# A change to a kernel

A Trainium2 kernel in raw Bass. Each change is traced through the code before it is run; then its result is given, and at the end why.

## The inputs

From the reference program:

~~~python
kernel_name = 'mk_adj_preln_d1_adj_r2_fe6a57'
_drawn_inputs = setup_inputs
def setup_inputs(seed: int=0):
    np.random.seed(seed)
    _w = jnp.asarray
    def _rec_inputs():
        import jax
        import jax.numpy as jnp
        _gk = jax.random.key(seed)
        x = -1.003e-05 + 0.01 * jax.random.normal(jax.random.fold_in(_gk, 1), (8192, 128), jnp.float32)
        _w = (1.0 + jnp.arange(8192, dtype=jnp.float32)) ** (-0.5)
        _w = _w / _w.mean()
        _pij = jnp.clip(0.00195312 * _w[:, None] * _w[None, :], 0.0, 1.0)
        _a = jax.random.uniform(jax.random.fold_in(_gk, 2), (8192, 8192)) < _pij
        adj = _a.astype(jnp.int32)
        return (x, adj)
    x, adj = _rec_inputs()
    def _L0_gnn_setup():
        import jax, jax.numpy as jnp
        import numpy as np
        EPS = 1e-07
        MAX_NORM = 1.0 - 0.001
        ALPHA = 0.2
        NEG_INF = -9000000000000000.0
        def _proj(x, max_norm=MAX_NORM):
            norm = jnp.clip(jnp.linalg.norm(x, axis=-1, keepdims=True), EPS)
            return jnp.where(norm > max_norm, x / norm * max_norm, x)
        def _logmap0(x):
            norm = jnp.clip(jnp.linalg.norm(x, axis=-1, keepdims=True), EPS, 1.0 - EPS)
            return jnp.arctanh(norm) * x / norm
        def _expmap0(v):
            norm = jnp.clip(jnp.linalg.norm(v, axis=-1, keepdims=True), EPS)
            return jnp.tanh(norm) * v / norm
        key = jax.random.key(seed)
        k1, k2, k3 = jax.random.split(key, 3)
        N, D = (6144, 128)
        x = jax.random.normal(k1, (N, D), dtype=jnp.float32) * 0.01
        adj = jax.random.randint(k2, (N, N), 0, 2, dtype=jnp.int32)
        a = jax.random.normal(k3, (2 * D, 1), dtype=jnp.float32) * 0.2
        a = _proj(a, 0.9)
        return {'x': x, 'adj': adj, 'a': a}
    _L0_gnn_all = _L0_gnn_setup()
    _L0_gnn_in = {k: v for k, v in _L0_gnn_all.items() if k in ('a',)}
    del _L0_gnn_all
    return {'x': x, 'adj': adj, 'L0_gnn_a': _L0_gnn_in['a']}
def setup_inputs(seed=0):
    import zlib
    import numpy as np
    out = dict(_drawn_inputs(seed))
    spreads = {}
    factors = {}
    for name, (base, spread) in spreads.items():
        noise = np.random.default_rng([zlib.crc32(name.encode()), seed]).standard_normal(out[name].shape)
        drawn = base * np.exp(spread * noise) if base else spread * noise
        out[name] = jnp.asarray(drawn.astype(out[name].dtype))
    for name, factor in factors.items():
        out[name] = (out[name] * factor).astype(out[name].dtype)
    return out
~~~

## The kernel

This version passes the check below.

~~~python
from contextlib import ExitStack
import concourse.bass as bass
from concourse import mybir
ALU = mybir.AluOpType
ACT = mybir.ActivationFunctionType
AX_X = mybir.AxisListType.X
F32 = mybir.dt.float32
BF16 = mybir.dt.bfloat16
I32 = mybir.dt.int32
RMAX = bass.bass_isa.ReduceOp.max
P = 128
def gat_kernel(nc: bass.Bass, x: bass.AP, adj: bass.AP, att: bass.AP, out: bass.AP,
               a8_dram: bass.AP, brow_dram: bass.AP):
    N, D = x.shape
    NT = N // P
    R = 4
    BLK = R * P
    NB = N // BLK
    QW = 2048
    NQ = N // QW
    SQ = QW // P
    ST = N // P
    DV = D + 1
    SLOPE = 0.2
    UP = 1.0 - SLOPE
    LN_EPS = 1e-5
    EPS = 1e-7
    NMAX = 1.0 - 2.0 ** -23
    MAX_NORM = 1.0 - 0.001
    BSC = 2.0 ** -24
    MARGIN = 80.0
    CH = 8
    NCH = NT // CH
    LAG = 1
    QRING = 6
    D_OF_16 = (0, 3)
    T_OF_16 = (5, 8, 11, 13)
    V_OF_16 = D_OF_16 + T_OF_16
    TC = len(T_OF_16)
    MC = (SQ - TC) * P
    BANKS, AHEAD = 5, 4
    LEAD_A, LEAD_D = 2, 4
    BY_DVE = 2 * R
    SQUARES_AT, TANH_AT, SCALED_AT = 9, 45, 54
    CONSTANTS = (0.5, 1.5)
    C_HALF, C_3HALF = range(2)
    ROOT_MAGIC = 0x5F3759DF
    TINY = 1e-30
    assert NB * BLK == N and D == P and SQ == 16 and ST == NQ * SQ
    with ExitStack() as ctx:
        def sb(name, shape, dt=F32):
            return ctx.enter_context(nc.sbuf_tensor(name, shape, dt))
        def psum(name, shape, dt=F32):
            return ctx.enter_context(nc.psum_tensor(name, shape, dt))
        def sem(name):
            return ctx.enter_context(nc.semaphore(name))
        s_sb = sb("s_sb", [P, QRING * R * QW], BF16)
        v = sb("v", [P, NT, DV])
        sc = sb("sc", [P, R * TC * P], BF16)
        mt = sb("mt", [P, 2, R * TC, P], BF16)
        brow = sb("brow", [P, N], BF16)
        junk = sb("junk", [P, QW], BF16)
        a8row = sb("a8row", [P, 2 * BLK])
        t_sb = sb("t_sb", [P, 3, BLK])
        p_sb = sb("p_sb", [P, 4, BLK])
        diag = sb("diag", [P, 2 * BLK], BF16)
        flag = sb("flag", [P, 2, R])
        musum = sb("musum", [P, DV])
        ident = sb("ident", [P, P])
        identb = sb("identb", [P, P], BF16)
        ones = sb("ones", [P, P])
        half = sb("half", [P, 1])
        avec = sb("avec", [P, 2])
        bns = sb("bns", [P, NT, 6])
        st = sb("st", [P, 16, NT])
        a8 = sb("a8", [P, NT])
        nb8 = sb("nb8", [P, NT])
        bias = sb("bias", [P, NT])
        rbias = sb("rbias", [P, NT])
        pbias = sb("pbias", [P, NT])
        mx = sb("mx", [P, 4])
        mxg = sb("mxg", [P, 4])
        glob = sb("glob", [P, 6])
        tr_a = sb("tr_a", [NT, P])
        bcol = sb("bcol", [P, NT], BF16)
        pm = sb("pm", [P, R, NQ])
        rs = sb("rs", [P, 6, R])
        acc_sb = sb("acc_sb", [P, R, DV])
        con = sb("con", [P, 2, R])
        xb = sb("xb", [P, R, D])
        ob = sb("ob", [P, R, D])
        fs = sb("fs", [P, 12, R])
        sq = sb("sq", [P, R, D])
        aoff = st[:, 5, :]
        u_t = s_sb[:, NQ * R * QW:QRING * R * QW].bitcast(F32)
        junk_p = p_sb[:, 0:2, :].rearrange("p k c -> p (k c)").bitcast(BF16)
        bnu = ob.rearrange("p r d -> p (r d)")[:, 0:6 * NT].rearrange("p (t k) -> p t k", k=6)
        mb = [psum(f"mb{i}", [P, 512]) for i in range(BANKS)]
        acc = psum("acc", [P, 3 * 512])
        ab_ps = acc[:, 0:2 * NT].rearrange("p (t k) -> p t k", k=2)
        mu_ps = acc[:, 512:512 + DV]
        tr_ps = acc[:, 1024:1024 + P]
        x_in = [sem(f"x_in{i}") for i in range(NCH)]
        a_in = sem("a_in")
        adj_in = [sem(f"adj_in{i}") for i in range(QRING * R)]
        scaled = sem("scaled")
        mt_in = [sem(f"mt_in{i}") for i in range(2)]
        consts = sem("consts")
        v_ones = sem("v_ones")
        mean_ok = sem("mean_ok")
        stats_ok = sem("stats_ok")
        sqrt_ok = sem("sqrt_ok")
        relu_act = sem("relu_act")
        norm_ok = sem("norm_ok")
        ut_ps = sem("ut_ps")
        ut_sb = sem("ut_sb")
        ab_ok = sem("ab_ok")
        log_in = sem("log_in")
        log_ok = sem("log_ok")
        fac_ok = sem("fac_ok")
        v_act = sem("v_act")
        mu_ok = sem("mu_ok")
        mu_out = sem("mu_out")
        mx_ok = sem("mx_ok")
        mxg_ok = sem("mxg_ok")
        rows_in = sem("rows_in")
        rows_ps = sem("rows_ps")
        rows_sb = sem("rows_sb")
        rows_out = sem("rows_out")
        brow_ps = sem("brow_ps")
        brow_sb = sem("brow_sb")
        a8_in = [sem(f"a8_in{p}") for p in range(2)]
        dve_c = sem("dve_c")
        pool_c = sem("pool_c")
        signs = sem("signs")
        signs_act = sem("signs_act")
        rowmax = sem("rowmax")
        diag_ok = sem("diag_ok")
        flag_ok = sem("flag_ok")
        bits_ok = sem("bits_ok")
        masked = sem("masked")
        t_ok = sem("t_ok")
        score_ok = sem("score_ok")
        summed = sem("summed")
        exp_ok = sem("exp_ok")
        pv_ok = sem("pv_ok")
        first_ok = sem("first_ok")
        acc_out = sem("acc_out")
        sq_ok = sem("sq_ok")
        seed_ok = sem("seed_ok")
        root_ok = sem("root_ok")
        inv_ok = sem("inv_ok")
        gain_ok = sem("gain_ok")
        tanh_in = sem("tanh_in")
        tanh_ok = sem("tanh_ok")
        xb_in = sem("xb_in")
        ob_mul = sem("ob_mul")
        ob_ok = sem("ob_ok")
        last_ok = sem("last_ok")
        out_ok = sem("out_ok")
        x_view = x.rearrange("(t p) d -> p t d", p=P)
        block = ctx.enter_context(nc.Block())
        def mask_at(quarter, r, n=1):
            c = (quarter % QRING * R + r) * QW
            return s_sb[:, c:c + n * QW]
        def vd(t):
            return v[:, t, 0:D]
        def bank_of(b, pair):
            return (2 * b + pair) % 3 * 512
        def is_d(g):
            return g % 16 in D_OF_16
        def is_t(g):
            return g % 16 in T_OF_16
        def is_v(g):
            return g % 16 in V_OF_16
        def tile_of(g):
            k = g % 16
            if is_t(g):
                return SQ - TC + T_OF_16.index(k)
            return k - sum(t < k for t in T_OF_16)
        def col_of(g):
            return g % ST // SQ * SQ + tile_of(g)
        def upto(g, steps):
            return g // 16 * len(steps) + sum(k < g % 16 for k in steps)
        def d_upto(g):
            return upto(g, D_OF_16)
        def v_upto(g):
            return upto(g, V_OF_16)
        def v_at(n):
            return n // len(V_OF_16) * 16 + V_OF_16[n % len(V_OF_16)]
        def a_upto(g):
            return g - v_upto(g)
        def m_upto(g):
            return g - upto(g, T_OF_16)
        def bank(g):
            return mb[m_upto(g) % BANKS]
        def bank_before(g):
            n = m_upto(g) - BANKS
            per = 16 - TC
            return n // per * 16 + [k for k in range(16) if k not in T_OF_16][n % per]
        def wait_mask(engine, item):
            if item < BY_DVE:
                engine.wait_ge(signs, item // 2 + 1)
            elif item < NQ * R:
                engine.wait_ge(signs_act, item - BY_DVE + 1)
            else:
                engine.wait_ge(signs, (item - NQ * R + BY_DVE) // 2 + 1)
        def wait_entries(engine, item):
            q = item // R
            engine.wait_ge(adj_in[item % (QRING * R)], 16 * (q // QRING + 1))
        @block.sync
        def _(sp):
            for c in range(NCH):
                sp.dma_start(v[:, c * CH:(c + 1) * CH, 0:D],
                             x_view[:, c * CH:(c + 1) * CH, :]).then_inc(x_in[c], 16)
                if c == 0:
                    for k in range(2):
                        sp.dma_start(avec[:, k:k + 1], att[k * P:(k + 1) * P, :]).then_inc(a_in, 16)
            sp.wait_ge(rows_sb, 1)
            sp.dma_start(a8_dram.rearrange("(t p) -> t p", p=P), tr_a[:, :]).then_inc(rows_out, 16)
            sp.wait_ge(rows_out, 16)
            sp.dma_start(a8row[:, 0:BLK], a8_dram[0:BLK].partition_broadcast(P)).then_inc(a8_in[0], 16)
            def scores(b):
                if b != 1:
                    sp.wait_ge(t_ok, v_upto((b - 1) * ST))
                    sp.wait_ge(score_ok, a_upto((b - 1) * ST))
                sp.dma_start(a8row[:, b % 2 * BLK:b % 2 * BLK + BLK],
                             a8_dram[b * BLK:b * BLK + BLK].partition_broadcast(P)).then_inc(a8_in[b % 2], 16)
            def rows(t, b):
                return t[b * BLK:b * BLK + BLK, :].rearrange("(r p) d -> p r d", p=P)
            def store(b):
                sp.wait_ge(ob_ok, 16 * (b + 1))
                sp.dma_start(rows(out, b), ob[:, :, :]).then_inc(out_ok, 16)
            def transpose(q):
                sp.wait_ge(scaled, q + 1)
                if q >= 2:
                    sp.wait_ge(t_ok, v_upto((q - 1) * SQ))
                sp.dma_start_transpose(mt[:, q % 2, :, :], sc[:, :]).then_inc(mt_in[q % 2], 16)
            scores(1)
            transpose(0)
            for b in range(NB):
                transpose(b * NQ + 1)
                if 0 < b < NB - 1:
                    scores(b + 1)
                transpose(b * NQ + 2)
                transpose(b * NQ + 3)
                if b + 1 < NB:
                    transpose(b * NQ + 4)
                else:
                    sp.dma_start(xb[:, :, :], rows(x, b)).then_inc(xb_in, 16)
                if b > 0:
                    store(b - 1)
            for pair in range(2):
                sp.wait_ge(last_ok, pair + 1)
                rows_of = slice((NB - 1) * BLK + 2 * pair * P, (NB - 1) * BLK + (2 * pair + 2) * P)
                sp.dma_start(out[rows_of, :].rearrange("(r p) d -> p r d", p=P), ob[:, 2 * pair:2 * pair + 2, :]
                             ).then_inc(out_ok, 16)
            sp.wait_ge(out_ok, 16 * (NB + 1))
        @block.gpsimd
        def _(pool):
            G = nc.gpsimd
            G.memset(ident[:, :], 0.0).then_inc(pool_c, 1)
            G.memset(ones[:, :], 1.0)
            G.memset(half[:, :], 0.5)
            pool.wait_ge(pool_c, 1)
            G.affine_select(out=ident[:, :], in_=ident[:, :], compare_op=ALU.not_equal, fill=1.0,
                            base=0, pattern=[[-1, P]], channel_multiplier=1).then_inc(pool_c, 1)
            pool.wait_ge(pool_c, 2)
            G.tensor_copy(identb[:, :], ident[:, :]).then_inc(consts, 1)
            G.memset(v[:, :, D:DV], 1.0).then_inc(v_ones, 1)
            for c, value in enumerate(CONSTANTS):
                last = G.memset(con[:, c, :], value)
            last.then_inc(pool_c, 1)
            pool.wait_ge(pool_c, 3)
            links = [3]
            def chain(ins):
                links[0] += 1
                ins.then_inc(pool_c, 1)
                pool.wait_ge(pool_c, links[0])
            def load(q):
                if q >= NB * NQ:
                    return
                b, k = q // NQ, q % NQ
                if q >= QRING:
                    pool.wait_ge(masked, d_upto((q - QRING + 1) * SQ))
                    pool.wait_ge(summed, a_upto((q - QRING + 1) * SQ))
                    pool.wait_ge(mt_in[(q - QRING + 1) % 2], 16 * ((q - QRING + 1) // 2 + 1))
                for r in range(R):
                    G.dma_start(mask_at(q, r), adj[b * BLK + r * P:b * BLK + (r + 1) * P, k * QW:(k + 1) * QW]
                                ).then_inc(adj_in[(q * R + r) % (QRING * R)], 16)
            def root(done):
                y, w = fs[:, 4, :], fs[:, 3, :]
                pool.wait_ge(seed_ok, done)
                chain(G.tensor_tensor(fs[:, 1, :], fs[:, 2, :], con[:, C_HALF, :], ALU.mult))
                for k in range(3):
                    chain(G.tensor_tensor(w, y, y, ALU.mult))
                    chain(G.tensor_tensor(w, w, fs[:, 1, :], ALU.mult))
                    chain(G.tensor_tensor(w, con[:, C_3HALF, :], w, ALU.subtract))
                    chain(G.tensor_tensor(y, y, w, ALU.mult))
                G.tensor_tensor(fs[:, 5, :], fs[:, 2, :], y, ALU.mult).then_inc(root_ok, 1)
            def add_x(done):
                pool.wait_ge(ob_mul, R * done)
                G.dma_start(ob[:, :, :], x[(done - 1) * BLK:done * BLK, :].rearrange("(r p) d -> p r d", p=P),
                            accum_op=ALU.add).then_inc(ob_ok, 16)
            pool.wait_ge(x_in[4], 16)
            for q in range(NQ):
                load(q)
            pool.wait_ge(mx_ok, 1)
            G.partition_all_reduce(mxg[:, 0:3], mx[:, 0:3], P, RMAX).then_inc(mxg_ok, 1)
            pool.wait_ge(ab_ok, 1)
            for q in range(NQ, QRING):
                load(q)
            chain(G.tensor_tensor(fs[:, 1, :], con[:, C_HALF, :], con[:, C_HALF, :], ALU.mult))
            for b in range(NB):
                if b > 0:
                    load(b * NQ + 5)
                load(b * NQ + 6)
                load(b * NQ + 7)
                if b > 0:
                    root(b)
                load(b * NQ + 8)
                if b > 0:
                    add_x(b)
        @block.scalar
        def _(act):
            def sign(item):
                wait_entries(act, item)
                of = mask_at(item // R, item % R)
                nc.scalar.activation(of, of, ACT.Sign).then_inc(signs_act, 1)
            def score(g):
                b, j = g // ST, col_of(g)
                act.wait_ge(a8_in[b % 2], b // 2 * 16 + 16)
                if m_upto(g) < BANKS:
                    act.wait_ge(bits_ok, 1)
                elif is_d(bank_before(g)):
                    act.wait_ge(t_ok, v_upto(bank_before(g) + 1))
                else:
                    act.wait_ge(exp_ok, bank_before(g) + 1)
                nc.scalar.activation(bank(g)[:, :], a8row[:, b % 2 * BLK:b % 2 * BLK + BLK], ACT.Relu,
                                     bias=rbias[:, j:j + 1]).then_inc(score_ok, 1)
            def exp_step(g):
                j = col_of(g)
                if is_v(g):
                    act.wait_ge(t_ok, v_upto(g + 1))
                    source, offset = t_sb[:, v_upto(g) % 3, :], bias[:, j:j + 1]
                else:
                    act.wait_ge(summed, a_upto(g + 1))
                    source, offset = bank(g)[:, :], pbias[:, j:j + 1]
                if g >= 4:
                    act.wait_ge(pv_ok, g - 3)
                nc.scalar.activation(p_sb[:, g % 4, :], source, ACT.Exp, bias=offset).then_inc(exp_ok, 1)
            def square(done, r):
                act.wait_ge(acc_out, 2 * done)
                nc.scalar.activation(sq[:, r, :], acc_sb[:, r, 0:D], ACT.Square, accum_out=fs[:, 11, r:r + 1]
                                     ).then_inc(sq_ok, 1)
            def scaled_sum(done, r):
                act.wait_ge(gain_ok, done)
                if done > 1:
                    act.wait_ge(out_ok, 16 * (done - 1))
                nc.scalar.activation(ob[:, r, :], acc_sb[:, r, 0:D], ACT.Copy, scale=fs[:, 10, r:r + 1]
                                     ).then_inc(ob_mul, 1)
            def tanh(done):
                act.wait_ge(tanh_in, done)
                nc.scalar.activation(fs[:, 7, :], fs[:, 6, :], ACT.Tanh).then_inc(tanh_ok, 1)
            def act_block(b):
                for j in range(ST):
                    g = b * ST + j
                    if b > 0 and SQUARES_AT <= j < SQUARES_AT + R:
                        square(b, j - SQUARES_AT)
                    if b > 0 and j == TANH_AT:
                        tanh(b)
                    if b > 0 and SCALED_AT <= j < SCALED_AT + R:
                        scaled_sum(b, j - SCALED_AT)
                    exp_step(g)
                    if g + AHEAD < NB * ST and not is_v(g + AHEAD):
                        score(g + AHEAD)
            def tile_copy(g):
                act.wait_ge(ut_ps, g + 1)
                nc.scalar.activation(u_t[:, g * 512:(g + 1) * 512], mb[g % 4][:, :], ACT.Copy).then_inc(ut_sb, 1)
            act.wait_ge(consts, 1)
            nc.scalar.activation(glob[:, 5:6], half[:, 0:1], ACT.Sqrt).then_inc(sqrt_ok, 1)
            for c in range(NCH + 1):
                for t in range(c * CH, min((c + 1) * CH, NT)):
                    if t == c * CH:
                        act.wait_ge(mean_ok, c + 1)
                    nc.scalar.activation(vd(t), vd(t), ACT.Relu, bias=st[:, 6, t:t + 1]).then_inc(relu_act, 1)
                if c == NCH:
                    act.wait_ge(stats_ok, 1)
                    nc.scalar.activation(st[:, 4, :], st[:, 3, :], ACT.Sqrt).then_inc(sqrt_ok, 1)
                    act.wait_ge(norm_ok, 1)
                    nc.scalar.activation(st[:, 8, :], st[:, 7, :], ACT.Sqrt).then_inc(sqrt_ok, 1)
                for g in range(max(2 * c - 3, 0), 2 * c - 1):
                    if c == NCH and g == 2 * c - 2:
                        act.wait_ge(log_in, 1)
                        nc.scalar.activation(st[:, 11, :], st[:, 10, :], ACT.Ln).then_inc(log_ok, 1)
                    tile_copy(g)
            tile_copy(NT // 4 - 1)
            for item in range(BY_DVE, BY_DVE + 2):
                sign(item)
            act.wait_ge(rows_ps, 1)
            nc.scalar.activation(tr_a[:, :], tr_ps[0:NT, 0:P], ACT.Copy).then_inc(rows_sb, 1)
            for n in range(NT // 4):
                act.wait_ge(brow_ps, n + 1)
                nc.scalar.activation(brow[:, n * 4 * P:(n + 1) * 4 * P], mb[n % 4][:, :], ACT.Copy
                                     ).then_inc(brow_sb, 1)
                if n % 4 == 3:
                    sign(BY_DVE + 2 + n // 4)
            for item in range(BY_DVE + 6, NQ * R):
                sign(item)
            for t in range(NT):
                nc.scalar.activation(vd(t), vd(t), ACT.Copy, scale=st[:, 13, t:t + 1]).then_inc(v_act, 1)
            for g in range(AHEAD):
                if not is_v(g):
                    score(g)
            for b in range(NB):
                act_block(b)
            tanh(NB)
        @block.vector
        def _(dve):
            links = [0]
            def link(ins):
                links[0] += 1
                ins.then_inc(dve_c, 1)
                dve.wait_ge(dve_c, links[0])
            V = nc.vector
            def make_mask(item):
                if item >= NB * NQ * R:
                    return
                wait_entries(dve, item)
                wait_entries(dve, item + 1)
                of = mask_at(item // R, item % R, 2)
                V.tensor_scalar(of, of, 1.0, None, ALU.min).then_inc(signs, 1)
            for c in range(NCH + 1):
                cs = slice(c * CH, (c + 1) * CH)
                if c < NCH:
                    dve.wait_ge(x_in[c], 16)
                    for t in range(c * CH, (c + 1) * CH):
                        last = V.bn_stats(bns[:, t, :], vd(t))
                    link(last)
                    link(V.tensor_tensor(st[:, 0, cs], bns[:, cs, 1], bns[:, cs, 4], ALU.add))
                    V.tensor_scalar(st[:, 6, cs], st[:, 0, cs], -0.5, None, ALU.mult).then_inc(mean_ok, 1)
                else:
                    link(V.tensor_tensor(st[:, 1, :], bns[:, :, 1], bns[:, :, 4], ALU.subtract))
                    link(V.tensor_tensor(st[:, 2, :], bns[:, :, 2], bns[:, :, 5], ALU.add))
                    link(V.tensor_tensor(st[:, 1, :], st[:, 1, :], st[:, 1, :], ALU.mult))
                    link(V.tensor_scalar(st[:, 2, :], st[:, 2, :], 1.0 / D, LN_EPS, ALU.mult, ALU.add))
                    V.scalar_tensor_tensor(st[:, 3, :], st[:, 1, :], 0.25, st[:, 2, :], ALU.mult, ALU.add
                                           ).then_inc(stats_ok, 1)
                if c > 0:
                    if c >= NCH - 1:
                        make_mask(2 * (c - NCH + 1))
                    for t in range((c - 1) * CH, c * CH):
                        if t % 4 == 0:
                            dve.wait_ge(relu_act, t + 4)
                        last = V.bn_stats(bnu[:, t, :], vd(t))
            link(last)
            link(V.tensor_tensor(st[:, 0, :], bnu[:, :, 1], bnu[:, :, 1], ALU.mult))
            link(V.tensor_tensor(st[:, 1, :], bnu[:, :, 4], bnu[:, :, 4], ALU.mult))
            link(V.tensor_tensor(st[:, 2, :], bnu[:, :, 2], bnu[:, :, 5], ALU.add))
            link(V.tensor_tensor(st[:, 0, :], st[:, 0, :], st[:, 1, :], ALU.add))
            V.scalar_tensor_tensor(st[:, 7, :], st[:, 0, :], D / 2.0, st[:, 2, :], ALU.mult, ALU.add
                                   ).then_inc(norm_ok, 1)
            dve.wait_ge(sqrt_ok, 2)
            link(V.reciprocal(st[:, 5, :], st[:, 4, :]))
            dve.wait_ge(sqrt_ok, 3)
            link(V.tensor_tensor(st[:, 8, :], st[:, 8, :], st[:, 5, :], ALU.mult))
            link(V.tensor_scalar(st[:, 8, :], st[:, 8, :], EPS, NMAX, ALU.max, ALU.min))
            link(V.tensor_scalar(st[:, 9, :], st[:, 8, :], -1.0, 1.0, ALU.mult, ALU.add))
            link(V.reciprocal(st[:, 9, :], st[:, 9, :]))
            V.scalar_tensor_tensor(st[:, 10, :], st[:, 8, :], 1.0, st[:, 9, :], ALU.add, ALU.mult
                                   ).then_inc(log_in, 1)
            link(V.tensor_tensor(st[:, 12, :], st[:, 8, :], st[:, 8, :], ALU.mult))
            link(V.tensor_scalar(st[:, 13, :], st[:, 12, :], 1.0 / 13, 1.0 / 11, ALU.mult, ALU.add))
            for k in (9, 7, 5, 3, 1):
                link(V.tensor_tensor(st[:, 13, :], st[:, 13, :], st[:, 12, :], ALU.mult))
                link(V.tensor_scalar(st[:, 13, :], st[:, 13, :], 1.0 / k, None, ALU.add))
            link(V.reciprocal(st[:, 9, :], st[:, 8, :]))
            dve.wait_ge(log_ok, 1)
            link(V.scalar_tensor_tensor(st[:, 14, :], st[:, 11, :], 0.5, st[:, 9, :], ALU.mult, ALU.mult))
            link(V.tensor_scalar(st[:, 15, :], st[:, 8, :], 0.2, None, ALU.is_lt))
            link(V.tensor_tensor(st[:, 13, :], st[:, 13, :], st[:, 14, :], ALU.subtract))
            link(V.tensor_tensor(st[:, 13, :], st[:, 13, :], st[:, 15, :], ALU.mult))
            link(V.tensor_tensor(st[:, 13, :], st[:, 13, :], st[:, 14, :], ALU.add))
            link(V.tensor_tensor(st[:, 13, :], st[:, 13, :], st[:, 5, :], ALU.mult))
            dve.wait_ge(ab_ok, 1)
            V.scalar_tensor_tensor(a8[:, :], ab_ps[:, :, 0], UP, st[:, 13, :], ALU.mult, ALU.mult)
            link(V.tensor_tensor(st[:, 1, :], ab_ps[:, :, 1], st[:, 13, :], ALU.mult))
            link(V.tensor_scalar(st[:, 2, :], st[:, 1, :], -1.0, None, ALU.mult))
            V.tensor_reduce(mx[:, 0:1], a8[:, :], AX_X, ALU.max)
            V.tensor_reduce(mx[:, 1:2], st[:, 1, :], AX_X, ALU.max)
            V.tensor_reduce(mx[:, 2:3], st[:, 2, :], AX_X, ALU.max).then_inc(mx_ok, 1)
            V.tensor_scalar(nb8[:, :], st[:, 1, :], -UP, None, ALU.mult)
            V.tensor_scalar(rbias[:, :], st[:, 1, :], UP, None, ALU.mult)
            dve.wait_ge(mxg_ok, 1)
            link(V.tensor_scalar(glob[:, 1:2], mxg[:, 2:3], -1.0, -1.0, ALU.mult, ALU.add))
            V.tensor_scalar(bcol[:, :], st[:, 1, :], glob[:, 1:2], BSC, ALU.subtract, ALU.mult
                            ).then_inc(rows_in, 1)
            link(V.tensor_tensor(glob[:, 5:6], mxg[:, 0:1], mxg[:, 1:2], ALU.add))
            link(V.scalar_tensor_tensor(glob[:, 3:4], mxg[:, 1:2], SLOPE, glob[:, 5:6], ALU.mult, ALU.max))
            link(V.tensor_scalar(glob[:, 0:1], glob[:, 3:4], MARGIN, None, ALU.add))
            link(V.tensor_tensor(glob[:, 4:5], glob[:, 0:1], glob[:, 1:2], ALU.subtract))
            V.tensor_scalar(aoff, a8[:, :], -1.0, glob[:, 4:5], ALU.mult, ALU.add)
            V.scalar_tensor_tensor(glob[:, 2:3], glob[:, 1:2], -SLOPE, glob[:, 0:1], ALU.mult, ALU.add)
            V.tensor_scalar(bias[:, :], st[:, 1, :], glob[:, 0:1], None, ALU.subtract)
            V.tensor_scalar(pbias[:, :], st[:, 1, :], SLOPE, glob[:, 0:1], ALU.mult, ALU.subtract)
            make_mask(4)
            make_mask(6)
            def row_max(item, product=junk[:, :]):
                k, r = item // R % NQ, item % R
                V.tensor_tensor_reduce(product, mask_at(item // R, r), brow[:, k * QW:(k + 1) * QW], 1.0,
                                       -1.0, ALU.mult, ALU.max, pm[:, r, k:k + 1]).then_inc(rowmax, 1)
            def scale(q):
                if q >= NB * NQ:
                    return
                if q > 0:
                    dve.wait_ge(mt_in[(q - 1) % 2], 16 * ((q - 1) // 2 + 1))
                for r in range(R):
                    last = V.tensor_scalar(sc[:, r * TC * P:(r + 1) * TC * P], mask_at(q, r)[:, MC:QW],
                                           rs[:, 4, r:r + 1], None, ALU.mult)
                last.then_inc(scaled, 1)
            maxima = [NQ * R]
            def next_max(item):
                if item < NB * NQ * R:
                    wait_mask(dve, item)
                    dve.wait_ge(rowmax, maxima[0])
                    row_max(item)
                    maxima[0] += 1
            def after(n):
                dve.wait_ge(dve_c, n)
            def counted(ins):
                links[0] += 1
                ins.then_inc(dve_c, 1)
                return links[0]
            def row_stats(b, stage):
                if stage == 0:
                    dve.wait_ge(rowmax, maxima[0])
                    counted(V.tensor_reduce(rs[:, 0, :], pm[:, :, :], AX_X, ALU.max))
                if stage == 1:
                    after(links[0])
                    V.scalar_tensor_tensor(rs[:, 1, :], rs[:, 0, :], -1.0 / BSC, aoff[:, b * R:b * R + R],
                                           ALU.mult, ALU.add)
                    V.tensor_scalar(flag[:, b % 2, :], rs[:, 0, :], 0.0, None, ALU.is_le).then_inc(flag_ok, 1)
                    counted(V.tensor_scalar(rs[:, 2, :], rs[:, 0, :], -SLOPE / BSC, glob[:, 2:3],
                                            ALU.mult, ALU.add))
                if stage == 2:
                    after(links[0])
                    counted(V.tensor_tensor(rs[:, 4, :], rs[:, 1, :], rs[:, 2, :], ALU.min))
                if stage == 3:
                    if b > 1:
                        dve.wait_ge(masked, d_upto((b - 1) * ST))
                        dve.wait_ge(summed, a_upto((b - 1) * ST))
                    after(links[0])
                    for r in range(R):
                        c = b % 2 * BLK + r * P
                        last = V.tensor_scalar(diag[:, c:c + P], identb[:, :], rs[:, 4, r:r + 1], None, ALU.mult)
                    last.then_inc(diag_ok, 1)
            def step(g):
                b, j, n = g // ST, col_of(g), v_upto(g)
                scores, t = a8row[:, b % 2 * BLK:b % 2 * BLK + BLK], t_sb[:, n % 3, :]
                if n >= 3:
                    dve.wait_ge(exp_ok, v_at(n - 3) + 1)
                if is_d(g):
                    dve.wait_ge(masked, d_upto(g) + 1)
                    offsets = bank(g)[:, :]
                else:
                    q, c = g // SQ, T_OF_16.index(g % 16)
                    dve.wait_ge(mt_in[q % 2], 16 * (q // 2 + 1))
                    offsets = mt[:, q % 2, :, :].rearrange("p (r c) k -> p r c k", c=TC)[:, :, c, :]
                    scores, t = scores.rearrange("p (r k) -> p r k", k=P), t.rearrange("p (r k) -> p r k", k=P)
                V.scalar_tensor_tensor(t, scores, nb8[:, j:j + 1], offsets, ALU.max, ALU.add).then_inc(t_ok, 1)
            x2, y = fs[:, 2, :], fs[:, 4, :]
            def fin_sums(done, pair):
                if pair == 0:
                    dve.wait_ge(first_ok, done)
                    if 1 < done < NB:
                        dve.wait_ge(ob_mul, R * (done - 1))
                else:
                    dve.wait_ge(pv_ok, done * ST)
                for r in (2 * pair, 2 * pair + 1):
                    c = bank_of(done - 1, pair) + r % 2 * DV
                    last = V.scalar_tensor_tensor(acc_sb[:, r, :], musum[:, :], flag[:, (done - 1) % 2, r:r + 1],
                                                  acc[:, c:c + DV], ALU.mult, ALU.add)
                last.then_inc(acc_out, 1)
            def fin_den(done):
                dve.wait_ge(acc_out, 2 * done)
                counted(V.reciprocal(fs[:, 0, :], acc_sb[:, :, D]))
            def fin_squares(done, stage):
                if stage == 0:
                    dve.wait_ge(sq_ok, R * done)
                after(links[0])
                counted(V.tensor_tensor(fs[:, 11, :], fs[:, 11, :], fs[:, 0, :], ALU.mult))
            def fin_seed(done, stage):
                after(links[0])
                if stage == 0:
                    counted(V.tensor_scalar(x2, fs[:, 11, :], TINY, None, ALU.max))
                else:
                    V.tensor_scalar(y.bitcast(I32), x2.bitcast(I32), -0.5, float(ROOT_MAGIC),
                                    ALU.mult, ALU.add).then_inc(seed_ok, 1)
            def fin_norm(done):
                dve.wait_ge(root_ok, done)
                V.tensor_scalar(fs[:, 6, :], fs[:, 5, :], EPS, None, ALU.max).then_inc(tanh_in, 1)
                V.tensor_scalar(fs[:, 8, :], y, 1.0 / EPS, None, ALU.min).then_inc(inv_ok, 1)
            def fin_gain(done, stage):
                if stage == 0:
                    dve.wait_ge(tanh_ok, done)
                    dve.wait_ge(inv_ok, done)
                    counted(V.scalar_tensor_tensor(fs[:, 9, :], fs[:, 7, :], MAX_NORM, fs[:, 8, :], ALU.min,
                                                   ALU.mult))
                else:
                    after(links[0])
                    V.tensor_tensor(fs[:, 10, :], fs[:, 9, :], fs[:, 0, :], ALU.mult).then_inc(gain_ok, 1)
            def finish(b, k, slot):
                if (k, slot) == (0, 1):
                    fin_sums(b, 0)
                    fin_sums(b, 1)
                if (k, slot) == (0, 2):
                    fin_den(b)
                if (k, slot) in ((1, 0), (1, 1)):
                    fin_squares(b, slot)
                if (k, slot) in ((1, 2), (1, 3)):
                    fin_seed(b, slot - 2)
                if (k, slot) == (2, 4):
                    fin_norm(b)
                if (k, slot) in ((3, 0), (3, 1)):
                    fin_gain(b, slot)
            def dve_block(b):
                dve.wait_ge(a8_in[b % 2], b // 2 * 16 + 16)
                for k in range(NQ):
                    item = (b + 1) * (NQ * R) + R * k
                    for slot in range(len(V_OF_16)):
                        step(b * ST + k * SQ + V_OF_16[slot])
                        if b > 0:
                            finish(b, k, slot)
                        if (b, k, slot) == (0, 0, 0):
                            dve.wait_ge(mu_ok, 1)
                            V.tensor_copy(musum[:, :], mu_ps).then_inc(mu_out, 1)
                            scale(0)
                        if slot == 0:
                            if (b, k) != (0, 0):
                                next_max(item + 1)
                            else:
                                make_mask(item)
                        if slot == 1:
                            make_mask(item + 2)
                            if b == 0 and k < 2:
                                next_max(NQ * R + k)
                        if slot == 2:
                            next_max(item + 2)
                        if slot == 3:
                            next_max(item + 3)
                        if slot == 4 and k < NQ - 1:
                            scale(b * NQ + k + 1)
                            make_mask(item + 4)
                        if slot == 4 and k == NQ - 1:
                            if b + 1 < NB:
                                row_stats(b + 1, 0)
                                row_stats(b + 1, 1)
                            make_mask(item + 4)
                            if b + 1 < NB:
                                row_stats(b + 1, 2)
                                row_stats(b + 1, 3)
                            scale(b * NQ + k + 1)
                        if slot == 5:
                            next_max(item + 4)
            for k in range(NQ):
                dve.wait_ge(brow_sb, 4 * (k + 1))
                for r in range(R):
                    wait_mask(dve, R * k + r)
                    if R * k + r >= 2:
                        dve.wait_ge(rowmax, R * k + r - 1)
                    row_max(R * k + r, (junk[:, :], junk_p)[r % 2])
            dve.wait_ge(consts, 1)
            for stage in range(4):
                row_stats(0, stage)
            for b in range(NB):
                dve_block(b)
            b = NB - 1
            dve.wait_ge(ob_mul, R * b)
            fin_sums(NB, 0)
            fin_sums(NB, 1)
            dve.wait_ge(acc_out, 2 * NB)
            counted(V.reciprocal(fs[:, 0, :], acc_sb[:, :, D]))
            after(counted(V.tensor_tensor(sq[:, :, :], acc_sb[:, :, 0:D], acc_sb[:, :, 0:D], ALU.mult)))
            counted(V.tensor_reduce(fs[:, 11, :], sq[:, :, :], AX_X, ALU.add))
            fin_squares(NB, 1)
            fin_squares(NB, 1)
            after(links[0])
            after(counted(V.tensor_scalar(x2, fs[:, 11, :], TINY, None, ALU.max)))
            after(counted(V.tensor_scalar(y.bitcast(I32), x2.bitcast(I32), -0.5, float(ROOT_MAGIC),
                                          ALU.mult, ALU.add)))
            w = fs[:, 3, :]
            for k in range(3):
                after(counted(V.tensor_tensor(w, y, y, ALU.mult)))
                after(counted(V.scalar_tensor_tensor(w, w, -0.5, x2, ALU.mult, ALU.mult)))
                after(counted(V.scalar_tensor_tensor(y, w, 1.5, y, ALU.add, ALU.mult)))
            after(counted(V.tensor_tensor(fs[:, 5, :], x2, y, ALU.mult)))
            V.tensor_scalar(fs[:, 6, :], fs[:, 5, :], EPS, None, ALU.max).then_inc(tanh_in, 1)
            V.tensor_scalar(fs[:, 8, :], y, 1.0 / EPS, None, ALU.min).then_inc(inv_ok, 1)
            fin_gain(NB, 0)
            fin_gain(NB, 1)
            dve.wait_ge(gain_ok, NB)
            dve.wait_ge(xb_in, 16)
            dve.wait_ge(out_ok, 16 * b)
            for r in range(R):
                last = V.scalar_tensor_tensor(ob[:, r, :], acc_sb[:, r, 0:D], fs[:, 10, r:r + 1], xb[:, r, :],
                                              ALU.mult, ALU.add)
                if r % 2 == 1:
                    last.then_inc(last_ok, 1)
        @block.tensor
        def _(pe):
            T = nc.tensor
            pe.wait_ge(consts, 1)
            pe.wait_ge(a_in, 32)
            for g in range(NT // 4 + 2):
                if g < NT // 4:
                    pe.wait_ge(relu_act, 4 * g + 4)
                    if g >= 4:
                        pe.wait_ge(ut_sb, g - 3)
                    for k in range(4):
                        last = T.transpose(mb[g % 4][:, k * P:(k + 1) * P], vd(4 * g + k), ident[:, :])
                    last.then_inc(ut_ps, 1)
                if g >= 2:
                    pe.wait_ge(ut_sb, g - 1)
                    for t in range(4 * (g - 2), 4 * (g - 1)):
                        last = T.matmul(ab_ps[:, t, :], u_t[:, t * P:(t + 1) * P], avec[:, :],
                                        start=True, stop=True)
            last.then_inc(ab_ok, 1)
            pe.wait_ge(rows_in, 1)
            T.transpose(tr_ps[0:NT, 0:P], a8[:, :], ident[:, :]).then_inc(rows_ps, 1)
            for n in range(NT // 4):
                if n >= 4:
                    pe.wait_ge(brow_sb, n - 3)
                for k in range(4):
                    last = T.matmul(mb[n % 4][:, k * P:(k + 1) * P],
                                    bcol[:, 4 * n + k:4 * n + k + 1].broadcast_to([P, P]), identb[:, :],
                                    start=True, stop=True)
                last.then_inc(brow_ps, 1)
            pe.wait_ge(brow_sb, NT // 4)
            for full in mb:
                for r in range(R):
                    last = T.matmul(full[:, r * P:(r + 1) * P], identb[:, :], identb[:, :],
                                    start=(r == 0), stop=True, skip_group_check=True)
            last.then_inc(bits_ok, 1)
            pe.wait_ge(v_ones, 1)
            for t in range(NT):
                pe.wait_ge(v_act, t + 1)
                last = T.matmul(mu_ps, ones[:, :], v[:, t, :], start=(t == 0), stop=(t == NT - 1))
            last.then_inc(mu_ok, 1)
            def mask_step(g):
                if is_t(g):
                    return
                b, q, c = g // ST, g // SQ, tile_of(g) * P
                if g % ST == 0:
                    pe.wait_ge(diag_ok, b + 1)
                if g % SQ == 0:
                    wait_mask(pe, R * q + R - 1)
                if not is_d(g):
                    pe.wait_ge(score_ok, a_upto(g + 1))
                elif m_upto(g) >= BANKS and is_d(bank_before(g)):
                    pe.wait_ge(t_ok, v_upto(bank_before(g) + 1))
                elif m_upto(g) >= BANKS:
                    pe.wait_ge(exp_ok, bank_before(g) + 1)
                for r in range(R):
                    last = T.matmul(bank(g)[:, r * P:(r + 1) * P], mask_at(q, r)[:, c:c + P],
                                    diag[:, b % 2 * BLK + r * P:b % 2 * BLK + (r + 1) * P],
                                    start=(is_d(g) and r == 0), stop=True, skip_group_check=True)
                last.then_inc(masked if is_d(g) else summed, 1)
            def product_step(g, pairs=(0, 1)):
                b, j = g // ST, g % ST
                pe.wait_ge(exp_ok, g + 1)
                for pair in pairs:
                    if j == 0 and b > 0:
                        pe.wait_ge(acc_out, 2 * b - 2 + pair)
                    if g == 0 and pair == 1:
                        pe.wait_ge(mu_out, 1)
                    for r in (2 * pair, 2 * pair + 1):
                        c = bank_of(b, pair) + r % 2 * DV
                        last = T.matmul(acc[:, c:c + DV], p_sb[:, g % 4, r * P:(r + 1) * P], v[:, col_of(g), :],
                                        start=(j == 0 and r % 2 == 0), stop=True, skip_group_check=True)
                    if pair == 0 and j == ST - 1:
                        last.then_inc(first_ok, 1)
                if 1 in pairs:
                    last.then_inc(pv_ok, 1)
            TOTAL = NB * ST
            def masks(first, n):
                for g in range(first + LEAD_D, first + LEAD_D + n):
                    if 0 <= g < TOTAL and is_d(g):
                        mask_step(g)
                for g in range(first + LEAD_A, first + LEAD_A + n):
                    if 0 <= g < TOTAL and not is_d(g):
                        mask_step(g)
            masks(-LEAD_D, LEAD_D)
            for g in range(0, TOTAL + LAG, 2):
                masks(g, 2)
                if g > 0 and (g - LAG - 1) % ST == 0:
                    product_step(g - LAG - 1, (1,))
                for behind in (g - LAG, g - LAG + 1):
                    if 0 <= behind < TOTAL:
                        product_step(behind, (0,) if behind % ST == 0 else (0, 1))
def kernel(x, adj, L0_gnn_a):
    import numpy as _np
    import concourse.bacc as _bacc
    from concourse import mybir as _mybir
    from concourse.bass_utils import run_bass_kernel_spmd as _run
    nc = _bacc.Bacc("TRN2", target_bir_lowering=False, num_devices=1)
    arrays, args = {}, []
    for name, value in (("x", x), ("adj", adj), ("att", L0_gnn_a)):
        a = _np.ascontiguousarray(value)
        arrays[f"in_{name}_dram"] = a
        args.append(nc.dram_tensor(f"in_{name}_dram", a.shape, _mybir.dt.from_np(a.dtype), kind="ExternalInput").ap())
    n, d = arrays["in_x_dram"].shape
    args.append(nc.dram_tensor("out_0_dram", (n, d), _mybir.dt.float32, kind="ExternalOutput").ap())
    args.append(nc.dram_tensor("a8_rows_dram", (n,), _mybir.dt.float32, kind="Internal").ap())
    args.append(nc.dram_tensor("b_rows_dram", (n,), _mybir.dt.bfloat16, kind="Internal").ap())
    gat_kernel(nc, *args)
    r = _run(nc, [arrays], core_ids=[0])
    return r.results[0]["out_0_dram"]
~~~

## The check

Each version is built for the chip and then run in the instruction-level simulator with its race detector on. The run must end, and the outputs must be finite and agree with the reference within bounds. A version can fail by a data race, a semaphore race, a deadlock, NaN or inf, wrong values, a read of memory that it has not written, or a refusal by the build. The simulator fills memory that was never written with NaN and refuses most reads of bytes that still belong to an earlier tile.

## Change 1, to the kernel above

~~~diff
--- before.py
+++ after.py
@@ -33,8 +33,8 @@
     NCH = NT // CH
     LAG = 1
     QRING = 6
-    D_OF_16 = (0, 3)
-    T_OF_16 = (5, 8, 11, 13)
+    D_OF_16 = (1,)
+    T_OF_16 = (4, 7, 10, 13)
     V_OF_16 = D_OF_16 + T_OF_16
     TC = len(T_OF_16)
     MC = (SQ - TC) * P
@@ -610,15 +610,15 @@
                     after(links[0])
                     V.tensor_tensor(fs[:, 10, :], fs[:, 9, :], fs[:, 0, :], ALU.mult).then_inc(gain_ok, 1)
             def finish(b, k, slot):
-                if (k, slot) == (0, 1):
+                if (k, slot) == (0, 0):
                     fin_sums(b, 0)
                     fin_sums(b, 1)
-                if (k, slot) == (0, 2):
+                if (k, slot) == (0, 1):
                     fin_den(b)
-                if (k, slot) in ((1, 0), (1, 1)):
-                    fin_squares(b, slot)
-                if (k, slot) in ((1, 2), (1, 3)):
-                    fin_seed(b, slot - 2)
+                if (k, slot) in ((0, 4), (1, 0)):
+                    fin_squares(b, k)
+                if (k, slot) in ((1, 1), (1, 2)):
+                    fin_seed(b, slot - 1)
                 if (k, slot) == (2, 4):
                     fin_norm(b)
                 if (k, slot) in ((3, 0), (3, 1)):
@@ -646,12 +646,11 @@
                                 next_max(NQ * R + k)
                         if slot == 2:
                             next_max(item + 2)
-                        if slot == 3:
                             next_max(item + 3)
-                        if slot == 4 and k < NQ - 1:
+                        if slot == 3 and k < NQ - 1:
                             scale(b * NQ + k + 1)
                             make_mask(item + 4)
-                        if slot == 4 and k == NQ - 1:
+                        if slot == 3 and k == NQ - 1:
                             if b + 1 < NB:
                                 row_stats(b + 1, 0)
                                 row_stats(b + 1, 1)
@@ -660,7 +659,7 @@
                                 row_stats(b + 1, 2)
                                 row_stats(b + 1, 3)
                             scale(b * NQ + k + 1)
-                        if slot == 5:
+                        if slot == 4:
                             next_max(item + 4)
             for k in range(NQ):
                 dve.wait_ge(brow_sb, 4 * (k + 1))
~~~

### Trace

1. The hunks in order.
 - Constants: `D_OF_16` goes from (0, 3) to (1,), and `T_OF_16` from (5, 8, 11, 13) to (4, 7, 10, 13). `V_OF_16` becomes (1, 4, 7, 10, 13). Touched through these: the banks `mb`, `t_sb`, `mt`, `diag`, and the counts `masked`, `summed`, `score_ok`, `t_ok`.
 - `finish`: `fin_sums` moves to slot 0, `fin_den` to slot 1, `fin_squares` to (0,4) and (1,0), `fin_seed` to (1,1) and (1,2). Touched: `acc`, `acc_sb`, `fs`.
 - `dve_block`: `next_max(item + 3)` joins slot 2.
 - `scale`, `make_mask(item + 4)` and `row_stats` go from slot 4 to slot 3.
 - `next_max(item + 4)` goes from slot 5 to slot 4.

2. Shapes and counts. `TC` stays 4, so `sc`, `mt` and `MC` = 1536 keep their sizes. Non-T steps are 0,1,2,3,5,6,8,9,11,12,14,15, twelve of them, which matches `per = 16 - TC`. `tile_of` maps 0..3 to 0..3, 5 to 4, 6 to 5, up to 15 to 11, and 4,7,10,13 to 12..15. All sixteen tiles are covered once. `v_at` uses `len(V_OF_16)` = 5: n=5 gives 16+1 = 17, correct. No literal 6 is left behind, and slots run 0..4, so the last `next_max` is reached.

3. Bank reuse. Does a D bank get freed before its next score? Step 1 has m=1, bank 1. The next user has m=6, which is step 8. `score(8)` sees `bank_before(8)` = 1, a D step, and waits `t_ok` >= `v_upto(2)` = 1. It is issued after `exp_step(4)`, which already waits `t_ok` 2. For D step 17, m=13, the previous user has m=8, step 11, and PE waits `exp_ok` 12. Both close.

4. `fin_sums` at slot 0. For b=1, DVE runs `step(65)`, then waits `first_ok` 1 and `pv_ok` 64. `pv_ok` 64 needs the product of step 63, hence `exp_ok` 64, whose last V step is 61, already issued by DVE. PE's `masks(64, 2)` needs the scores of 66 and 67, issued after `exp_step` 62 and 63. No cycle shows. `fin_squares(b, 0)` at (0,4) waits `sq_ok` 4b from squares at ACT steps 9..12, and `square` needs only `acc_out`. DVE has by then issued `step(b*64+13)`, and ACT steps up to 12 need only earlier V steps. Closed.

5. `fin_squares(b, k)` passes k=0 at (0,4) and k=1 at (1,0), so each stage runs once. Its operand `fs[:, 0, :]` comes from the counted reciprocal at (0,1), and `after(links[0])` covers it. `fin_seed` gets stages 0 and 1 at slots 1 and 2. Sound.

6. The new D position in PE's order. `masks(first, n)` issues D steps with lead 4 before the others with lead 2. The prologue `masks(-LEAD_D, LEAD_D)` is first=-4, n=4. The D loop covers 0..3 and issues `mask_step(1)`. The other loop covers -2..1 and issues `mask_step(0)` afterwards. So step 1 precedes step 0 on PE.

7. What does `mask_step(1)` wait on? The diag wait is `if g % ST == 0: pe.wait_ge(diag_ok, b + 1)`, and 1 % 64 is not 0. The mask wait is `if g % SQ == 0`, also false. `if not is_d(g)` is false, and both `elif` branches need `m_upto(g) >= BANKS`, while m=1. So this step has no wait of its own. It goes straight to four matmuls reading `mask_at(0, r)` and `diag[:, r*P:(r+1)*P]`.

8. Is an earlier PE wait strong enough? PE has waited `consts`, `a_in`, `rows_in`, `brow_sb` 16, `v_ones` and `v_act` 64. `diag` for block 0 is written in `row_stats(0, 3)` by DVE, after all sixteen `row_max` instructions, with `last.then_inc(diag_ok, 1)`. ACT's `v_act` scaling waits on nothing from DVE that follows those row maxima. `rows_in` also fires before them. Nothing orders the diag write before PE's read. Under the old tuple the first D step was 0, which took the `diag_ok` wait before any read.

9. A later trip: step 65, block 1, the second half of `diag`. It is issued at first=60, since 60+4+1 = 65, while step 64 with its `diag_ok` 2 wait comes at first=62. `mask_step(65)` has m=49, and the bank's previous user is m=44, step 59, so it waits `exp_ok` 60. That reaches back to DVE's step 58. The diag write sits in slot 3 of k=3, issued after step 58 (48+10) and before step 61. `exp_ok` 60 does not require it. PE's product of 59 comes after `masks(60, 2)`. The read is unordered again, and similarly at each later block, for example 129.

10. Mask reads in the same place. For q=4, items 16..19 were handled by DVE `make_mask` early in block 0, before steps whose `t_ok` is chained into `exp_ok` 60. That side is covered indirectly. For q=0, items 0..7 are DVE's (`BY_DVE` = 8), and items 0..3 precede `rows_in` through `make_mask(0)` and `make_mask(2)`. The fault is the diag read.

11. Consequence. The Trainium skill's overview page says engines run in parallel and synchronise only through semaphores, and that unsynced access to the same memory is a real hazard. If PE reached step 1 before DVE wrote `diag`, it would read unwritten SBUF filled with NaN. If it came later, the values would be fine, but the accesses would remain unordered. PE's arrival follows 64 ACT scalings and DVE's diag follows sixteen row maxima, so which comes first is a matter of timing.

12. Weighing. The missing order between DVE's `diag` write and PE's read in the first D step of each block holds on every schedule, while a NaN or unwritten read depends on timing. The forecast is a data race on `diag`, first between `row_stats(0, 3)` and `mask_step(1)`. The moves of `finish` and `scale` appear sound.

Verdict before the run: it fails with a data race (chance of passing: 4 in 100).

### Result

The version read memory that it had not written, or went out of bounds.

~~~text
RuntimeError: Attempt to read data for sbuf tensor diag (id: 15) accessed memory that's uninitialized
~~~

## Trying a fix

Step 7 found it: the refused read of `diag` (id 15) is likely `mask_step(1)`, which PE issues before `mask_step(0)` takes the `diag_ok` wait. A repair must hang that wait, and the `wait_mask` beside it, on the D step that PE issues first.

~~~diff
--- before.py
+++ after.py
@@ -750,7 +750,7 @@
                     return
                 b, q, c = g // ST, g // SQ, tile_of(g) * P
-                if g % ST == 0:
+                if g % ST == D_OF_16[0]:
                     pe.wait_ge(diag_ok, b + 1)
-                if g % SQ == 0:
+                if g % SQ == D_OF_16[0]:
                     wait_mask(pe, R * q + R - 1)
                 if not is_d(g):
~~~

Step 1 of each block and quarter precedes its step 0 on PE, so both waits cover all later reads. The new risk is a deadlock: PE waits for `diag_ok` 2 before step 65, having issued masks through 61 and products through 58. DVE writes that half after step 58, which needs only earlier exponentials, so no cycle appears. `exp_step(0)` is also ordered after the row maxima that use `p_sb`. A hidden fault in the moved stages remains possible. Chance of passing: 86 in 100.

The patched version passed the check.

The run confirms that the failing read is gone; the patched version was not run on a chip. The `diag_ok` wait cures the fault and gives up no part of the change. "A repair must hang" the `wait_mask` too is false: `diag_ok` follows row maxima that waited for those masks. "Needs only earlier exponentials" is false: `step(58)` also waits for `mt_in`. A wait before the D loop of `masks` would also serve.

## Why change 1 failed

A wait in one engine's queue protects only what that queue issues after it, and what other engines order after that work. `masks` issues D steps with `LEAD_D` = 4 and the others with `LEAD_A` = 2, so a wait keyed to a step index guards a block only if that step is the first to read. Before the change it was, because step 0 was itself a D step. A chip would be harmed too: PE could multiply by unwritten or stale offsets.

The trace in hindsight. Steps 6 to 9 reached the fault; the class was wrong. Step 12 ranked the race first because it "holds on every schedule", while step 11 left the arrival order as "a matter of timing" and never estimated it. By the skill's formulas, counted from the first `brow` copy, ACT needs about 38 µs: 16 copies, 6 signs and 64 scalings with a pointer scale. DVE starts about 2 µs in and needs roughly 37 µs for sixteen `row_max` of 2048 at one element per cycle, then `row_stats`. This rough, narrow estimate (not run) puts PE slightly ahead, hence a read of unwritten bytes.

Step 10 checked q=4 and q=0 only. Step 17 is also issued before step 16, so before q=1's mask wait of the failing version. It waits `exp_ok` 12, which reaches DVE's step 10, issued after DVE waited for masks 4 to 7, so that order is covered. Step 8's list of earlier PE waits omits `relu_act` and `ut_sb`; neither orders `diag`. Step 4's "need only earlier V steps" is too strong: those ACT steps also wait for `summed` and `pv_ok` from PE; the patched version ran to its end, so no deadlock follows.

The trace also passed over `p_sb`: the odd `row_max` calls write `junk_p` there, and `exp_step(0)`, now fed by `summed`, is ordered after them through the `diag_ok` wait. The failing version still took that wait before the matmuls of `mask_step(0)`, so `p_sb` was safe there.

To carry over. When a step index moves between groups issued with different leads, recompute which step reaches the queue first and whether the waits keyed to `g % ST == 0` still precede it. If the unordered read is the first use of a buffer, estimate both engines' arrival before choosing between a race and an unwritten read.
